# A change to a kernel

A Trainium2 kernel in raw Bass. Each change is traced through the code before it is run; then its result is given, and at the end why.

## The inputs

From the reference program:

~~~python
kernel_name = 'mk_prb_d2_jaxref_r8_26be14'
~~~

The reference program's inputs, by name, type and shape:

~~~text
L0_attn_x: float32 [32, 256, 128]
L0_attn_Wq: float32 [128, 128]
L0_attn_bq: float32 [128]
L0_attn_Wk: float32 [128, 128]
L0_attn_bk: float32 [128]
L0_attn_Wv: float32 [128, 128]
L0_attn_bv: float32 [128]
L0_attn_Wo: float32 [128, 128]
L0_attn_bo: float32 [128]
L0_ffn_gate_w: float32 [8, 128]
L0_ffn_wg: float32 [8, 128, 176]
L0_ffn_wu: float32 [8, 128, 176]
L0_ffn_wd: float32 [8, 176, 128]
L0_ffn_swg: float32 [128, 352]
L0_ffn_swu: float32 [128, 352]
L0_ffn_swd: float32 [352, 128]
L1_attn_Wq: float32 [128, 128]
L1_attn_bq: float32 [128]
L1_attn_Wk: float32 [128, 128]
L1_attn_bk: float32 [128]
L1_attn_Wv: float32 [128, 128]
L1_attn_bv: float32 [128]
L1_attn_Wu: float32 [128, 128]
L1_attn_bu: float32 [128]
L1_attn_Wo: float32 [128, 128]
L1_attn_bo: float32 [128]
L1_attn_scale: float32 [128]
L1_ffn_w_router: float32 [8, 128]
L1_ffn_w1: float32 [8, 128, 512]
L1_ffn_b1: float32 [8, 512]
L1_ffn_w2: float32 [8, 512, 128]
L1_ffn_b2: float32 [8, 128]
~~~

## The kernel

This version passes the check below. Parts that the changes do not touch are left out, as marked.

~~~python
from collections import deque
from contextlib import ExitStack
import concourse.bass as bass
import numpy as np
from concourse import mybir
from concourse.alu_op_type import AluOpType as ALU
F32 = mybir.dt.float32
I32 = mybir.dt.int32
BF16 = mybir.dt.bfloat16
ACT = mybir.ActivationFunctionType
AX = mybir.AxisListType.X
P = 128
B, S, C = 32, 256, 128
TOK = B * S
NT = TOK // P
GT = 4
NG = NT // GT
ST = 16
NS = NT // ST
gps = ST // GT
E = 8
K = 2
SLOTS = 512
SUB = SLOTS // P
NTILES = (K * TOK - E) // SLOTS + E
REGION = TOK + SLOTS
DUMMY = E * REGION
NDUMMY = NTILES - K * TOK // SLOTS
ROW = C + 2
TRASH = K * TOK
NPAD = E + NDUMMY
H0, D0 = 16, 8
H1, D1 = 8, 16
HEADS32 = 32 // D1
# ... lines 35 to 37 left out
FS = 352
FSC = [(0, 128), (128, 128), (256, 96)]
F1 = 512
NC1 = F1 // P
W0COLS = 2 * F0P + 2 * C
W1COLS = F1 + NC1 * C + NC1 + C
LN_EPS = 1e-5
RMS_EPS = 1e-8
GATE_EPS = 1e-20
BIG = 3.0e38
# ... lines 48 to 60 left out
    at, cols = {}, 0
# ... lines 62 to 64 left out
    return np.concatenate([b.astype(np.float32) for b in blocks.values()], axis=1), at
def return_addresses():
    token = np.arange(NT)[None, :] * P + np.arange(P)[:, None]
    return np.stack([token + k * TOK for k in range(K)], axis=1).astype(np.int32)
def padding_addresses():
    n = np.arange(NPAD * SUB).reshape(1, NPAD, SUB)
    return (TRASH + n * P + np.arange(P).reshape(P, 1, 1)).astype(np.int32)
class Line:
    def __init__(self, engine, sem):
        self.e, self.sem, self.n, self.met = engine, sem, 0, {}
    def need(self, *marks):
        for sem, n in marks:
            if self.met.get(sem.name, 0) < n:
                self.e.wait_ge(sem, n)
                self.met[sem.name] = n
    def did(self, ins):
        self.n += 1
        ins.then_inc(self.sem, 1)
        return (self.sem, self.n)
class Arrival:
    def __init__(self, sem):
        self.sem, self.n = sem, 0
    def by(self, ins):
        self.n += 16
        ins.then_inc(self.sem, 16)
        return (self.sem, self.n)
    @property
    def all(self):
        return (self.sem, self.n)
class Slot:
    def __init__(self, ap, arrival=None):
        self.ap, self.freed, self.arrival = ap, (), arrival
class Ring:
    def __init__(self, slots):
        self.free = deque(slots)
    def has(self, n):
        return len(self.free) >= n
    def take(self):
        return self.free.popleft()
    def give(self, slot, *marks):
        slot.freed = marks
        self.free.append(slot)
class Lane:
    def __init__(self, works, depth, gap=1):
        self.works, self.depth, self.gap, self.since, self.active = deque(works), depth, gap, gap, []
    def turn(self):
        self.since += 1
        if self.works and len(self.active) < self.depth and self.since >= self.gap and self.works[0][0]():
            self.active.append(self.works.popleft()[1])
            self.since = 0
        self.active = [w for w in self.active if next(w, "done") != "done"]
        return bool(self.works or self.active)
def emit(*lanes, until=None):
    for _ in range(20000):
        going = [lane.turn() for lane in lanes]
        if not any(going) or (until is not None and not (until.works or until.active)):
            return
    raise AssertionError("the lanes wait for each other")
def build(nc, t, out):
    const_np, at = constants()
    with ExitStack() as ctx:
        def sb(name, shape, dt=F32):
            return ctx.enter_context(nc.sbuf_tensor(name, shape, dt))
        def sem(name):
            return ctx.enter_context(nc.semaphore(name))
        pe = Line(nc.tensor, sem("pe_done"))
        dve = Line(nc.vector, sem("dve_done"))
        act = Line(nc.scalar, sem("act_done"))
        pool = Line(nc.gpsimd, sem("pool_done"))
        sp = Line(nc.sync, sem("sp_done"))
        sp_e, act_e, dve_e, pe_e, pool_e = sp.e, act.e, dve.e, pe.e, pool.e
        sent = nc.dram_tensor("sent", (DUMMY + NDUMMY * SLOTS, ROW), F32, kind="Internal").ap()
        padding = nc.dram_tensor("padding", (E * SLOTS, ROW), F32, kind="Internal").ap()
        back = nc.dram_tensor("back", (TRASH + NPAD * SLOTS, C), F32, kind="Internal").ap()
        X = sb("X", [P, NT, C])
# ... lines 140 to 142 left out
        w_attn0 = sb("w_attn0", [P, 4 * C])
        w_attn1 = sb("w_attn1", [P, 5 * C])
        w_shared = sb("w_shared", [P, 2 * FS + 3 * C])
        gates = sb("gates", [P, 2 * E])
        cols = sb("cols", [P, 5])
        bo1 = sb("bo1", [P, C])
        ones_bf = sb("ones_bf", [P, P], BF16)
        before_bf = sb("before_bf", [P, P], BF16)
        bq0p1 = sb("bq0p1", [P, 1])
        pad_addresses = sb("pad_addresses", [P, NPAD, SUB], I32)
        def const(name):
            a, n = at[name]
            return consts[:, a:a + n]
        ident = const("ident")
        banks = [Slot(ctx.enter_context(nc.psum_tensor(f"bank{i}", [P, 512], F32))) for i in range(8)]
        psum = Ring(banks)
        def ring(name, n, shape, dt=F32, dma=False):
            return Ring([Slot(sb(f"{name}{i}", shape, dt), Arrival(sem(f"{name}{i}_dma")) if dma else None)
                         for i in range(n)])
        rows_ring = ring("rows", 2, [P, ST, K, ROW], dma=True)
        big = ring("big", 15, [P, 512])
        bigger = ring("bigger", 3, [P, 4 * 2 * C])
        brow_slot = bigger.free[0]
        brow = brow_slot.ap[0:1, 0:5 * C]
        x_in = t["x"].rearrange("(n p) c -> p n c", p=P)
        x_arrival = [Arrival(sem(f"x{s}_dma")) for s in range(NS)]
        const_arrival = Arrival(sem("const_dma"))
        weight_arrival = Arrival(sem("weight_dma"))
        x_here = []
        def load_x(s):
            a = x_arrival[s]
            for h in range(2):
                j = ST * s + 8 * h
                a.by(sp_e.dma_start(X[:, j:j + 8, :], x_in[:, j:j + 8, :]))
            x_here.append(a.all)
        load_x(0)
        for dst, src in ((consts[:], t["consts"]), (addresses[:], t["addresses"]), (pad_addresses[:], t["pad_addresses"]), (gates[:], t["gates"]),
                         (cols[:], t["cols"]), (brow, t["brow"])):
            const_arrival.by(act_e.dma_start(dst, src))
        consts_here = const_arrival.all
        for dst, src in ((w_attn0[:], t["w_attn0"]), (w_attn1[:], t["w_attn1"]),
                         (w_shared[:], t["w_shared"]), (bo1[:], t["bo1"])):
            weight_arrival.by(act_e.dma_start(dst, src))
        weights_here = weight_arrival.all
        for s in range(1, NS):
            load_x(s)
        dve.did(dve_e.memset(ones_bf[:], 1.0))
        dve.need(consts_here)
        dve.did(dve_e.tensor_copy(before_bf[:], const("before")))
        dve.did(dve_e.tensor_scalar(bq0p1[:], cols[:, 0:1], 1.0, None, ALU.add))
        F32R = mybir.dt.float32r
        brow_hi, brow_lo, ones_r = sb("brow_hi", [1, 5 * C], F32R), sb("brow_lo", [1, 5 * C], F32R), sb("ones_r", [1, P], F32R)
        m = dve.did(dve_e.tensor_copy(brow_hi[:], brow))
        dve.need(m)
        dve.did(dve_e.tensor_tensor(brow_lo[:], brow, brow_hi[:].bitcast(F32), ALU.subtract))
        brow_slot.freed = (dve.did(dve_e.tensor_scalar(ones_r[:], brow[:, 0:P], 0.0, 1.0, ALU.mult, ALU.add)),)
        dve.need(weights_here)
        wo1s = w_attn1[:, 4 * C:5 * C]
        made = dve.did(dve_e.tensor_scalar(wo1s, w_attn1[:, 4 * C:5 * C], cols[:, 3:4], 0.5, ALU.mult, ALU.mult))
        pe.need(consts_here, weights_here, made)
        act.need(consts_here, weights_here, made)
# ... lines 204 to 215 left out
        pads_slot.freed = (pads_kept,)
# ... lines 217 to 222 left out
        R1 = [sb(f"gatev{i}", [P, ST]) for i in range(10)]
        slot_i = [sb(f"slot{k}", [P, 2, ST], I32) for k in range(K)]
        scan = [sb(f"scan{i}", [P, 8 + ST, E]) for i in range(2)]
        base = [sb(f"base{i}", [P, E]) for i in range(2)]
        counts_8 = sb("counts_8", [1, 6, 8 + E])
        counts_i = sb("counts_i", [1, 2, E], I32)
        table_i = [sb(f"table_i{n}", [1, 2, NTILES], I32) for n in range(2)]
        starts_i = [sb(f"starts_i{n}", [1, E], I32) for n in range(2)]
        for i in range(2):
            scans_zero = dve.did(dve_e.memset(scan[i][:], 0.0))
        counts_zero = dve.did(dve_e.memset(counts_8[:], 0.0))
        dve.need(scans_zero, counts_zero)
        def inverse_root(out, v, add, scratch, v_ready, state):
            a, y, z = (scratch[:, i, :] for i in range(3))
            dve.need(v_ready)
            m = dve.did(dve_e.tensor_scalar(a, v, add, None, ALU.add))
            dve.need(m)
            m = dve.did(dve_e.tensor_scalar(z.bitcast(I32), a.bitcast(I32), 1, None, ALU.logical_shift_right))
            dve.need(m)
            m = dve.did(dve_e.tensor_scalar(y.bitcast(I32), z.bitcast(I32), -1.0, float(0x5F3759DF), ALU.mult, ALU.add))
            for i in range(4):
                if i % 2:
                    yield
                dve.need(m)
                m = dve.did(dve_e.tensor_tensor(z, y, y, ALU.mult))
                dve.need(m)
                m = dve.did(dve_e.scalar_tensor_tensor(z, z, -0.5, a, ALU.mult, ALU.mult))
                dve.need(m)
                m = dve.did(dve_e.scalar_tensor_tensor(out if i == 3 else y, z, 1.5, y, ALU.add, ALU.mult))
            state["root"] = m
        def normalise(layer, s, state):
            while not rows_ring.has(1):
                yield
# ... lines 256 to 299 left out
        def route(layer, s, state):
# ... lines 301 to 310 left out
            L = logits.ap[:, 0:ST * E].rearrange("p (a b) -> p a b", b=E)
            score, m1, m2, less, tmp, place, tmp2 = (r[:] for r in R8)
            def over_e(a):
                return a.unsqueeze(2).to_broadcast([P, ST, E])
            def over_j(a):
                return a.unsqueeze(1).to_broadcast([P, ST, E])
            best, second, z, p1, p2, den, w1, w2, e2, sl = (r[:] for r in R1)
            def v(ins):
                m = dve.did(ins)
                dve.need(m)
                return m
# ... lines 322 to 381 left out
            state["routed"][s] = (placed, filled, state["copied"][s])
        def send(layer, s, state):
            rows = state["rows"][s]
            pool.need(*state["routed"][s])
            for j in range(ST):
                for k in range(K):
                    m = rows.arrival.by(pool_e.indirect_dma_start(
                        out=sent, out_offset=bass.IndirectOffsetOnAxis(ap=slot_i[k][:, s % 2, j:j + 1], axis=0),
                        in_=rows.ap[:, j, k, :], in_offset=None))
                yield
            state["sent"][s % 2] = m
            rows_ring.give(rows, m)
        def plan(layer, state):
            last = base[NS % 2]
            scratch = bigger.take()
            dve.need(*scratch.freed)
            table_8 = scratch.ap[0:1, 0:2 * NTILES * E].rearrange("p (a b c) -> p a b c", a=2, b=NTILES)
            table_f = scratch.ap[0:1, 2 * NTILES * E:(2 * E + 5) * NTILES].rearrange("p (a b) -> p a b", b=NTILES)
            def v(ins):
                m = dve.did(ins)
                dve.need(m)
                return m
            n, up, c0, c1, nt, _ = (counts_8[:, i, 8:] for i in range(6))
            v(dve_e.tensor_copy(starts_i[layer][:], last[0:1, :]))
            v(dve_e.tensor_tensor(n, last[0:1, :], const("regions")[0:1, :], ALU.subtract))
            v(dve_e.tensor_scalar(counts_i[:, 0, :], n, float(SLOTS - 1), None, ALU.add))
            v(dve_e.tensor_scalar(counts_i[:, 1, :], counts_i[:, 0, :], SLOTS.bit_length() - 1, None,
                                  ALU.logical_shift_right))
            v(dve_e.tensor_copy(nt, counts_i[:, 1, :]))
            v(dve_e.tensor_copy(c0, nt))
            for i, d in enumerate((1, 2, 4)):
                a, b = 2 + i % 2, 2 + (i + 1) % 2
                v(dve_e.tensor_tensor(counts_8[:, b, 8:], counts_8[:, a, 8:], counts_8[:, a, 8 - d:8 + E - d], ALU.add))
            ends = counts_8[:, 3, 8:]
            tiles = const("tiles")[0:1, :]
            past, mine = table_8[:, 0, :, :], table_8[:, 1, :, :]
            shape = [1, NTILES, E]
            v(dve_e.tensor_tensor(past, tiles.unsqueeze(2).to_broadcast(shape),
                                  ends.unsqueeze(1).to_broadcast(shape), ALU.is_ge))
            v(dve_e.tensor_tensor(mine, past, nt.unsqueeze(1).to_broadcast(shape), ALU.mult))
            f = [table_f[:, i, :] for i in range(5)]
            v(dve_e.tensor_reduce(f[0], past, AX, ALU.add))
            v(dve_e.tensor_reduce(f[1], mine, AX, ALU.add))
            v(dve_e.tensor_tensor(f[2], tiles, f[1], ALU.subtract))
            v(dve_e.tensor_scalar(f[3], f[0], float(REGION), None, ALU.mult))
            v(dve_e.scalar_tensor_tensor(f[4], f[2], float(SLOTS), f[3], ALU.mult, ALU.add))
            v(dve_e.tensor_copy(table_i[layer][:, 1, :], f[4]))
            m = v(dve_e.tensor_scalar(table_i[layer][:, 0, :], f[0], float(E - 1), None, ALU.min))
            bigger.give(scratch, m)
            sp.need(m, pads_kept)
            for e in range(E):
                r = sp_e.value_load(starts_i[layer][0:1, e:e + 1], min_val=0, max_val=DUMMY - SLOTS)
                pad_arrival.by(sp_e.dma_start(sent[bass.ds(r, SLOTS), :].rearrange("(s p) c -> p s c", p=P),
                                              padding[e * SLOTS:(e + 1) * SLOTS, :].rearrange("(s p) c -> p s c", p=P)))
                yield
        def add_bias(o, a, b):
            pe_e.matmul(o, ones_r[:], brow_hi[:, a:b], start=False, stop=False)
            return pe_e.matmul(o, ones_r[:], brow_lo[:, a:b], start=False, stop=True)
        def attention0(g, state):
# ... lines 441 to 474 left out
                def half(s):
                    return s.ap[:, c0:c1].rearrange("p (a b) -> p a b", b=C)
# ... lines 477 to 539 left out
            state["X_after"][g] = m
        def shared(g, state):
            xg = xT[:, GT * g:GT * g + GT, :].rearrange("p a b -> p (a b)")
            pe.need(state["xT_ready"][g])
            h = []
            for c0, n in FSC:
                while not (psum.has(2) and big.has(2)):
                    yield
                gate, up = psum.take(), psum.take()
                pe.need(*gate.freed)
                m_g = pe.did(pe_e.matmul(gate.ap[0:n, :], w_shared[:, c0:c0 + n], xg, start=True, stop=True))
                pe.need(*up.freed)
                m_u = pe.did(pe_e.matmul(up.ap[0:n, :], w_shared[:, FS + c0:FS + c0 + n], xg, start=True, stop=True))
                s, hc = big.take(), big.take()
                act.need(m_g, *s.freed)
                m = act.did(act_e.activation(s.ap[0:n, :], gate.ap[0:n, :], ACT.Silu))
                psum.give(gate, m)
                dve.need(m, m_u, *hc.freed)
                m = dve.did(dve_e.tensor_tensor(hc.ap[0:n, :], s.ap[0:n, :], up.ap[0:n, :], ALU.mult))
                psum.give(up, m)
                big.give(s, m)
                h.append((hc, m, n))
                yield
            state["xT_free"][g] = (m_u,)
            while not psum.has(1):
                yield
            y = psum.take()
            pe.need(*y.freed, *(m for _, m, _ in h))
            for i in range(GT):
                for c, (hc, _, n) in enumerate(h):
                    m = pe_e.matmul(y.ap[:, i * C:(i + 1) * C], hc.ap[0:n, i * P:(i + 1) * P],
                                    w_shared[0:n, 2 * FS + c * C:2 * FS + (c + 1) * C], start=(c == 0), stop=(c == 2))
            m = pe.did(m)
            for hc, _, _ in h:
                big.give(hc, m)
            xr = X[:, GT * g:GT * g + GT, :].rearrange("p a b -> p (a b)")
            dve.need(m, state["X_after"][g])
            m = dve.did(dve_e.tensor_tensor(xr, xr, y.ap[:], ALU.add))
            psum.give(y, m)
            state["X_last"][g] = m
        stage = ring("stage", 3, [P, max(W0COLS, W1COLS)], dma=True)
        tile_in = ring("tile_in", 4, [P, SUB, ROW], dma=True)
        tile_out = ring("tile_out", 3, [P, SUB, C], dma=True)
        return_marks = {}
        def fetch(layer, n, state):
            while not (stage.has(1) and tile_in.has(1)):
                yield
            w, r = stage.take(), tile_in.take()
            if n == 0:
                sp.need(*state["sent"], pad_arrival.all)
            ncols = (W0COLS, W1COLS)[layer]
            e = sp_e.value_load(table_i[layer][0:1, 0, n:n + 1], min_val=0, max_val=E - 1)
            first = sp_e.value_load(table_i[layer][0:1, 1, n:n + 1], min_val=0, max_val=DUMMY + (NDUMMY - 1) * SLOTS)
            sp.need(*r.freed)
            r_here = r.arrival.by(sp_e.dma_start(
                r.ap[:], sent[bass.ds(first, SLOTS), :].rearrange("(s p) c -> p s c", p=P)))
            sp.need(*w.freed)
            w_here = w.arrival.by(sp_e.dma_start(
                w.ap[:, 0:ncols], t[f"experts{layer}"][bass.ds(e, 1), :, :].rearrange("a p n -> p (a n)")))
            state["fetched"][n] = (w, r, w_here, r_here)
        def expert_tile(layer, n, state):
# ... lines 601 to 608 left out
            x = big.take()
            x_eng = (dve, act)[layer == 0]
            x_eng.need(m, *x.freed)
            if layer == 0:
                x_ready = act.did(act_e.activation(x.ap[:], bank.ap[:], ACT.Copy))
            else:
                x_ready = dve.did(dve_e.tensor_copy(x.ap[:], bank.ap[:]))
            psum.give(bank, x_ready)
            yield
            pe.need(w_here, x_ready)
            h = []
            if layer == 0:
                while not (psum.has(3) and big.has(4)):
                    yield
                gate, up, tail = psum.take(), psum.take(), psum.take()
                pe.need(*gate.freed)
                m_g = pe.did(pe_e.matmul(gate.ap[:], w.ap[:, 0:P], x.ap[:], start=True, stop=True))
                pe.need(*up.freed)
                m_u = pe.did(pe_e.matmul(up.ap[:], w.ap[:, F0P + 64:2 * F0P], x.ap[:], start=True, stop=True))
# ... lines 628 to 642 left out
            else:
# ... lines 644 to 646 left out
                for c in range(NC1):
# ... lines 648 to 653 left out
                    act.need(m, w_here, *hc.freed)
                    m1 = act.did(act_e.activation(hc.ap[:], z.ap[:], ACT.Gelu, bias=w.ap[:, b1 + c:b1 + c + 1]))
                    psum.give(z, m1)
                    h.append((hc, m1, P))
                    if c % 2 == 1 and c < NC1 - 1:
                        yield
                big.give(x, m)
            yield
            while not (psum.has(1) and tile_out.has(1)):
                yield
            y = psum.take()
            pe.need(*y.freed, *(m for _, m, _ in h))
            for i in range(SUB):
                for c, (hc, _, k) in enumerate(h):
                    m = pe_e.matmul(y.ap[:, i * C:(i + 1) * C], hc.ap[0:k, i * P:(i + 1) * P],
                                    w.ap[0:k, down + c * C:down + (c + 1) * C], start=(c == 0), stop=(c == len(h) - 1))
            m_y = pe.did(m)
# ... lines 671 to 694 left out
        def collect(g, state):
            while not joined.has(K):
                yield
            sp.need(*return_marks.values())
            parts = []
            for k in range(K):
                part = joined.take()
                sp.need(*part.freed)
                rows = slice(k * TOK + g * GT * P, k * TOK + (g + 1) * GT * P)
                parts.append((part, part.arrival.by(sp_e.dma_start(
                    part.ap[:], back[rows, :].rearrange("(s p) c -> p s c", p=P)))))
            yield
            xr = X[:, GT * g:GT * g + GT, :]
            for part, here in parts:
                while g not in state["X_before"]:
                    yield
                dve.need(here, state["X_before"][g])
                m = dve.did(dve_e.tensor_tensor(xr, xr, part.ap[:], ALU.add))
                joined.give(part, m)
                state["X_before"][g] = m
            state["X_done"][g] = m
        joined = ring("joined", 4, [P, GT, C], dma=True)
        def attention1(g, state):
            xg = xT[:, GT * g:GT * g + GT, :]
            flat = xg.rearrange("p a b -> p (a b)")
            ready, mine = [], {}
            while not (big.has(6) and bigger.has(1) and psum.has(4)):
                yield
            q, k, kh = big.take(), big.take(), [big.take() for _ in range(HEADS32)]
            vu = bigger.take()
            pe.need(state["xT_ready"][g])
            for c, dst in ((0, q), (1, k)):
                bank, e = psum.take(), big.take()
                pe.need(*bank.freed)
                m = pe.did(pe_e.matmul(bank.ap[:], w_attn1[:, c * C:(c + 1) * C], flat, start=True, stop=True))
                act.need(m, *e.freed)
                m = act.did(act_e.activation(e.ap[:], bank.ap[:], ACT.Exp, bias=cols[:, 1 + c:2 + c]))
                dve.need(m)
                m = dve.did(dve_e.tensor_scalar(e.ap[:], e.ap[:], 1.0, -1.0, ALU.min, ALU.add))
                dve.need(m, *dst.freed)
                m = dve.did(dve_e.scalar_tensor_tensor(dst.ap[:], bank.ap[:], cols[:, 1 + c:2 + c], e.ap[:], ALU.add, ALU.max))
                psum.give(bank, m)
                big.give(e, m)
                ready.append(m)
                yield
            q_ready, k_ready = ready
            vu_ready = []
            for h in range(2):
                while not (psum.has(1) and big.has(1)):
                    yield
                bank, th = psum.take(), big.take()
                pe.need(*bank.freed)
                for i in range(2):
                    o = bank.ap[:, 2 * C * i:2 * C * (i + 1)]
                    pe_e.matmul(o, xg[:, 2 * h + i, :], w_attn1[:, 2 * C:4 * C], start=True, stop=False)
                    m = add_bias(o, 3 * C, 5 * C)
                m = pe.did(m)
                act.need(m, *th.freed)
                m = act.did(act_e.activation(th.ap[:], bank.ap[:], ACT.Tanh, scale=0.5))
                dve.need(m, *vu.freed)
                m = dve.did(dve_e.scalar_tensor_tensor(vu.ap[:, 512 * h:512 * (h + 1)], th.ap[:], 1.0, bank.ap[:], ALU.add, ALU.mult))
                psum.give(bank, m)
                big.give(th, m)
                vu_ready.append(m)
                if h == 0:
                    kh_ready = []
                    for s in range(HEADS32):
                        act.need(k_ready, *kh[s].freed)
                        kh_ready.append(act.did(act_e.activation(kh[s].ap[:], k.ap[:], ACT.Copy, scale=const("parity")[:, s:s + 1])))
                yield
            while not (psum.has(1) and small2.has(1)):
                yield
            bank = psum.take()
            pe.need(k_ready, *bank.freed)
            for h in range(2):
                m = pe_e.transpose(bank.ap[:, h * P:(h + 1) * P], k.ap[:, 2 * h * P:(2 * h + 1) * P], ident)
            m = pe.did(m)
            k_tok = small2.take()
            act.need(m, *k_tok.freed)
            k_tok_ready = act.did(act_e.activation(k_tok.ap[:], bank.ap[:, 0:2 * P], ACT.Copy))
            psum.give(bank, k_tok_ready)
            big.give(k, m)
            yield
            while not (psum.has(1) and small2.has(1)):
                yield
            kv_bank = psum.take()
            pe.need(k_tok_ready, *vu_ready, *kv_bank.freed)
            for h in range(2):
                m = pe_e.matmul(kv_bank.ap[:, h * P:(h + 1) * P], k_tok.ap[:, h * P:(h + 1) * P], vu.ap[:, 512 * h:512 * h + C],
                                start=True, stop=True)
            m = pe.did(m)
            small2.give(k_tok, m)
            kv = small2.take()
            dve.need(m, *kv.freed)
            kv_ready = dve.did(dve_e.tensor_tensor(kv.ap[:].rearrange("p (a b) -> p a b", b=P),
                                                   kv_bank.ap[:, 0:2 * P].rearrange("p (a b) -> p a b", b=P),
                                                   const("heads1").unsqueeze(1).to_broadcast([P, 2, P]), ALU.mult))
            psum.give(kv_bank, kv_ready)
            yield
            while not (psum.has(3) and big.has(2)):
                yield
            att_bank = psum.take()
            def energies(h, j):
# ... lines 798 to 812 left out
                else:
# ... lines 814 to 816 left out
                    pool.need(m)
                    blocks = energy.ap[:].rearrange("p (a b) -> p a b", b=P)
                    m = pool.did(pool_e.affine_select(out=blocks, in_=blocks, pattern=[[0, 4], [1, P]], compare_op=ALU.is_ge,
                                                      fill=0.0, base=0, channel_multiplier=-1))
                return energy, m
            def gather(h, j, energy, masked):
                pe.need(masked)
                for i in range(2):
                    for s in range(HEADS32):
                        head = HEADS32 * j + s
                        o, v0 = (2 * h + i) * C + head * D1, 512 * h + 256 * i + head * D1
                        m = pe_e.matmul(att_bank.ap[:, o:o + D1], energy.ap[:, (2 * i + s) * P:(2 * i + s + 1) * P],
                                        vu.ap[:, v0:v0 + D1], start=False, stop=(h == 1 and i == 1 and head == H1 - 1),
                                        skip_group_check=True)
                m = pe.did(m)
                big.give(energy, m)
                return m
            pending = []
            for h in range(2):
                for j in range(H1 // HEADS32):
                    while not (psum.has(1) and big.has(1)):
                        yield
                    pending.append((h, j, *energies(h, j)))
                    if h == 0 and j == 0:
                        pe.need(kv_ready, *att_bank.freed)
                        for b in range(2):
                            tile = 2 * b + 1
                            m = pe_e.matmul(att_bank.ap[:, tile * C:(tile + 1) * C], q.ap[:, tile * P:(tile + 1) * P],
                                            kv.ap[:, b * P:(b + 1) * P], start=(b == 0), stop=False, skip_group_check=True)
                        small2.give(kv, pe.did(m))
                    yield
                    if len(pending) > 1:
                        m = gather(*pending.pop(0))
            while pending:
                m = gather(*pending.pop(0))
            att_done = m
            big.give(q, m)
            for s in kh:
                big.give(s, m)
            while not (big.has(2) and sums.has(1)):
                yield
            sq, uo, ss = big.take(), big.take(), sums.take()
            act.need(att_done, *sq.freed, *ss.freed)
            for i in range(GT):
                m_sq = act.did(act_e.activation(sq.ap[:, i * C:(i + 1) * C], att_bank.ap[:, i * C:(i + 1) * C], ACT.Square,
                                                accum_out=ss.ap[:, 3, i:i + 1]))
            big.give(sq, m_sq)
            dve.need(m_sq, *uo.freed)
            m = dve.did(dve_e.tensor_tensor(uo.ap[:].rearrange("p (a b) -> p a b", b=C),
                                            att_bank.ap[:].rearrange("p (a b) -> p a b", b=C),
                                            vu.ap[:].rearrange("p (a b) -> p a b", b=2 * C)[:, :, C:2 * C], ALU.mult))
            psum.give(att_bank, m, m_sq)
            bigger.give(vu, m)
            uo_ready = m
            tot = ss.ap[:, 3, :]
            yield from inverse_root(ss.ap[:, 4, :], tot, 0.0, ss.ap[:, 0:3, :], m_sq, mine)
            dve.need(mine["root"])
            m = dve.did(dve_e.tensor_tensor(ss.ap[:, 0, :], tot, ss.ap[:, 4, :], ALU.mult))
            dve.need(m)
            m = dve.did(dve_e.tensor_scalar(ss.ap[:, 1, :], ss.ap[:, 0, :], float(C) ** -0.5, RMS_EPS, ALU.mult, ALU.add))
            dve.need(m)
            inv_ready = dve.did(dve_e.reciprocal(ss.ap[:, 5, :], ss.ap[:, 1, :]))
            yield
            while not (psum.has(1) and big.has(1)):
                yield
            bank = psum.take()
            pe.need(uo_ready, *bank.freed)
            for i in range(GT):
                m = pe_e.transpose(bank.ap[:, i * P:(i + 1) * P], uo.ap[:, i * C:(i + 1) * C], ident)
            m = pe.did(m)
            big.give(uo, m)
            uoT = big.take()
            act.need(m, *uoT.freed)
            m = act.did(act_e.activation(uoT.ap[:], bank.ap[:], ACT.Copy))
            psum.give(bank, m)
            yield
            while not psum.has(1):
                yield
            y = psum.take()
            pe.need(m, *y.freed)
            for i in range(GT):
                m = pe_e.matmul(y.ap[:, i * C:(i + 1) * C], uoT.ap[:, i * P:(i + 1) * P], wo1s, start=True, stop=True)
            m_y = pe.did(m)
            big.give(uoT, m_y)
            xr = X[:, GT * g:GT * g + GT, :]
            dve.need(state["X_done"][g], state["rows_read"][g])
            m = dve.did(dve_e.tensor_tensor(xr, xr, bo1[:].unsqueeze(1).to_broadcast([P, GT, C]), ALU.add))
            dve.need(m, m_y, inv_ready)
            for i in range(GT):
                m = dve.did(dve_e.scalar_tensor_tensor(X[:, GT * g + i, :], y.ap[:, i * C:(i + 1) * C], ss.ap[:, 5, i:i + 1],
                                                       X[:, GT * g + i, :], ALU.mult, ALU.add))
            psum.give(y, m)
            sums.give(ss, m)
            state["X_after"][g] = m
        small2 = ring("small2", 5, [P, 2 * P])
        sums = ring("sums", 3, [P, 6, GT])
        def new_state(**kw):
            return {"rows": {}, "rows_read": {}, "copied": {}, "routed": {}, "xT_ready": {}, "xT_free": {}, "X_done": {},
                    "X_after": {}, "X_last": {}, "sent": [None, None], "fetched": {}} | kw
        def when(d, *keys):
            return lambda: all(x in d for x in keys)
        def always():
            return True
        def lanes_of(layer, L, attention, attention_depth):
            return [
                Lane([(when(L["xT_ready"], g), attention(g, L)) for g in range(NG)], attention_depth, 2),
                Lane([(always, normalise(layer, s, L)) for s in range(NS)], 1),
                Lane([(when(L["xT_ready"], *range(s * gps, (s + 1) * gps)), route(layer, s, L)) for s in range(NS)], 1),
                Lane([(when(L["routed"], s), send(layer, s, L)) for s in range(NS)], 1),
            ]
        def fetches(layer, L):
            return Lane([(always, fetch(layer, n, L)) for n in range(NTILES)], 1)
        def experts(layer, L, gap):
            return Lane([(when(L["fetched"], n), expert_tile(layer, n, L)) for n in range(NTILES)], 3, gap)
        L0 = new_state(X_done={g: x_here[g // gps] for g in range(NG)})
        emit(*lanes_of(0, L0, attention0, 3))
        late = 3
        planned = Lane([(always, plan(0, L0))], 1)
        early_shared = Lane([(always, shared(g, L0)) for g in range(3)], 1)
        emit(planned, early_shared, fetches_0 := fetches(0, L0), until=early_shared)
        emit(planned, fetches_0, experts(0, L0, 3), Lane([(always, shared(g, L0)) for g in range(3, NG - late)], 1, 12))
        L1 = new_state(xT_free=L0["xT_free"], X_before=L0["X_last"])
        emit(Lane([(always, shared(g, L0)) for g in range(NG - late, NG)], 1),
             Lane([(always, collect(g, L1)) for g in range(NG)], 2, 2),
             *lanes_of(1, L1, attention1, 3))
        planned, fetches_1 = Lane([(always, plan(1, L1))], 1), fetches(1, L1)
        emit(planned, fetches_1, experts(1, L1, 3))
        out_arrival = Arrival(sem("out_dma"))
        y_out = out.rearrange("(n p) c -> p n c", p=P)
        L2 = new_state(X_before=L1["X_after"])
        def finish(g, state):
            yield from collect(g, state)
            act.need(state["X_done"][g])
            out_arrival.by(act_e.dma_start(y_out[:, GT * g:GT * g + GT, :], X[:, GT * g:GT * g + GT, :]))
        emit(Lane([(always, finish(g, L2)) for g in range(NG)], 2))
        act.need(out_arrival.all)
def kernel(**inputs):
# ... lines 954 to 956 left out
    def padded(a, n):
        return np.concatenate([a, np.zeros((*a.shape[:-1], n - a.shape[-1]), a.dtype)], axis=-1)
    def padded_rows(a, n):
        return np.concatenate([a, np.zeros((*a.shape[:-2], n - a.shape[-2], a.shape[-1]), a.dtype)], axis=-2)
# ... lines 961 to 965 left out
    b2 = np.broadcast_to(i["L1_ffn_b2"][:, None, :], (E, P, C))
    experts1 = np.concatenate([i["L1_ffn_w1"], w2, b1, b2], axis=2)
    swd = padded_rows(i["L0_ffn_swd"], 3 * P)
    arrays = {
        "x": i["L0_attn_x"].reshape(TOK, C),
        "consts": constants()[0],
        "addresses": return_addresses(),
        "pad_addresses": padding_addresses(),
        "gates": np.concatenate([i["L0_ffn_gate_w"].T, i["L1_ffn_w_router"].T], axis=1),
        "cols": np.stack([i["L0_attn_bq"], i["L1_attn_bq"], i["L1_attn_bk"], i["L1_attn_scale"], i["L1_attn_scale"]], axis=1),
        "brow": np.concatenate([i["L0_attn_bk"], i["L0_attn_bv"], i["L0_attn_bo"], i["L1_attn_bv"], i["L1_attn_bu"]])[None, :],
        "w_attn0": np.concatenate([i[f"L0_attn_W{n}"].T for n in "qkvo"], axis=1),
        "w_attn1": np.concatenate([i[f"L1_attn_W{n}"].T for n in "qkvuo"], axis=1),
        "w_shared": np.concatenate([i["L0_ffn_swg"], i["L0_ffn_swu"], swd[0:P], swd[P:2 * P], swd[2 * P:3 * P]], axis=1),
        "bo1": np.broadcast_to(i["L1_attn_bo"][None, :], (P, C)),
        "experts0": experts0,
        "experts1": experts1,
    }
    nc = bacc.Bacc("TRN2", target_bir_lowering=False, num_devices=1)
    feed, t = {}, {}
    for name, a in arrays.items():
        a = np.ascontiguousarray(a)
        feed[f"in_{name}"] = a
        t[name] = nc.dram_tensor(f"in_{name}", a.shape, mybir.dt.from_np(a.dtype), kind="ExternalInput").ap()
    out = nc.dram_tensor("out", (TOK, C), F32, kind="ExternalOutput").ap()
# ... lines 991 to 994 left out
~~~

## The check

Each version is built for the chip and then run in the instruction-level simulator with its race detector on. The run must end, and the outputs must be finite and agree with the reference within bounds. A version can fail by a data race, a semaphore race, a deadlock, NaN or inf, wrong values, a read of memory that it has not written, or a refusal by the build. The simulator fills memory that was never written with NaN and refuses most reads of bytes that still belong to an earlier tile.

## Change 1, to the kernel above

~~~diff
--- before.py
+++ after.py
@@ -105,14 +105,16 @@
         slot.freed = marks
         self.free.append(slot)
 class Lane:
-    def __init__(self, works, depth, gap=1):
+    def __init__(self, works, depth, gap=1, young_first=False):
+        self.step = -1 if young_first else 1
         self.works, self.depth, self.gap, self.since, self.active = deque(works), depth, gap, gap, []
     def turn(self):
         self.since += 1
         if self.works and len(self.active) < self.depth and self.since >= self.gap and self.works[0][0]():
             self.active.append(self.works.popleft()[1])
             self.since = 0
-        self.active = [w for w in self.active if next(w, "done") != "done"]
+        going = [w for w in self.active[::self.step] if next(w, "done") != "done"]
+        self.active = going[::self.step]
         return bool(self.works or self.active)
 def emit(*lanes, until=None):
     for _ in range(20000):
@@ -147,6 +149,7 @@
         cols = sb("cols", [P, 5])
         bo1 = sb("bo1", [P, C])
         ones_bf = sb("ones_bf", [P, P], BF16)
+        ones = sb("ones", [P, 1])
         before_bf = sb("before_bf", [P, P], BF16)
         bq0p1 = sb("bq0p1", [P, 1])
         pad_addresses = sb("pad_addresses", [P, NPAD, SUB], I32)
@@ -161,9 +164,10 @@
                          for i in range(n)])
         rows_ring = ring("rows", 2, [P, ST, K, ROW], dma=True)
         big = ring("big", 15, [P, 512])
-        bigger = ring("bigger", 3, [P, 4 * 2 * C])
-        brow_slot = bigger.free[0]
-        brow = brow_slot.ap[0:1, 0:5 * C]
+        stage = ring("stage", 3, [P, max(W0COLS, W1COLS)], dma=True)
+        v_heads = ring("v_heads", 3, [P, HEADS32, GT, C])
+        brow_slot = stage.free[0]
+        brow = brow_slot.ap[0:1, 0:4 * C]
         x_in = t["x"].rearrange("(n p) c -> p n c", p=P)
         x_arrival = [Arrival(sem(f"x{s}_dma")) for s in range(NS)]
         const_arrival = Arrival(sem("const_dma"))
@@ -187,11 +191,12 @@
         for s in range(1, NS):
             load_x(s)
         dve.did(dve_e.memset(ones_bf[:], 1.0))
+        dve.did(dve_e.memset(ones[:], 1.0))
         dve.need(consts_here)
         dve.did(dve_e.tensor_copy(before_bf[:], const("before")))
         dve.did(dve_e.tensor_scalar(bq0p1[:], cols[:, 0:1], 1.0, None, ALU.add))
         F32R = mybir.dt.float32r
-        brow_hi, brow_lo, ones_r = sb("brow_hi", [1, 5 * C], F32R), sb("brow_lo", [1, 5 * C], F32R), sb("ones_r", [1, P], F32R)
+        brow_hi, brow_lo, ones_r = sb("brow_hi", [1, 4 * C], F32R), sb("brow_lo", [1, 4 * C], F32R), sb("ones_r", [1, P], F32R)
         m = dve.did(dve_e.tensor_copy(brow_hi[:], brow))
         dve.need(m)
         dve.did(dve_e.tensor_tensor(brow_lo[:], brow, brow_hi[:].bitcast(F32), ALU.subtract))
@@ -228,6 +233,10 @@
         counts_i = sb("counts_i", [1, 2, E], I32)
         table_i = [sb(f"table_i{n}", [1, 2, NTILES], I32) for n in range(2)]
         starts_i = [sb(f"starts_i{n}", [1, E], I32) for n in range(2)]
+        half_bu = sb("half_bu", [P, 1])
+        dve.did(dve_e.tensor_scalar(half_bu[:], cols[:, 4:5], 0.5, None, ALU.mult))
+        for slot in v_heads.free:
+            slot.freed = (pool.did(pool_e.memset(slot.ap[:], 0.0)),)
         for i in range(2):
             scans_zero = dve.did(dve_e.memset(scan[i][:], 0.0))
         counts_zero = dve.did(dve_e.memset(counts_8[:], 0.0))
@@ -393,7 +402,7 @@
             rows_ring.give(rows, m)
         def plan(layer, state):
             last = base[NS % 2]
-            scratch = bigger.take()
+            scratch = stage.take()
             dve.need(*scratch.freed)
             table_8 = scratch.ap[0:1, 0:2 * NTILES * E].rearrange("p (a b c) -> p a b c", a=2, b=NTILES)
             table_f = scratch.ap[0:1, 2 * NTILES * E:(2 * E + 5) * NTILES].rearrange("p (a b) -> p a b", b=NTILES)
@@ -427,7 +436,7 @@
             v(dve_e.scalar_tensor_tensor(f[4], f[2], float(SLOTS), f[3], ALU.mult, ALU.add))
             v(dve_e.tensor_copy(table_i[layer][:, 1, :], f[4]))
             m = v(dve_e.tensor_scalar(table_i[layer][:, 0, :], f[0], float(E - 1), None, ALU.min))
-            bigger.give(scratch, m)
+            stage.give(scratch, m)
             sp.need(m, pads_kept)
             for e in range(E):
                 r = sp_e.value_load(starts_i[layer][0:1, e:e + 1], min_val=0, max_val=DUMMY - SLOTS)
@@ -577,7 +586,6 @@
             m = dve.did(dve_e.tensor_tensor(xr, xr, y.ap[:], ALU.add))
             psum.give(y, m)
             state["X_last"][g] = m
-        stage = ring("stage", 3, [P, max(W0COLS, W1COLS)], dma=True)
         tile_in = ring("tile_in", 4, [P, SUB, ROW], dma=True)
         tile_out = ring("tile_out", 3, [P, SUB, C], dma=True)
         return_marks = {}
@@ -614,6 +622,7 @@
             else:
                 x_ready = dve.did(dve_e.tensor_copy(x.ap[:], bank.ap[:]))
             psum.give(bank, x_ready)
+            yield
             yield
             pe.need(w_here, x_ready)
             h = []
@@ -659,6 +668,7 @@
                         yield
                 big.give(x, m)
             yield
+            yield
             while not (psum.has(1) and tile_out.has(1)):
                 yield
             y = psum.take()
@@ -718,10 +728,10 @@
             xg = xT[:, GT * g:GT * g + GT, :]
             flat = xg.rearrange("p a b -> p (a b)")
             ready, mine = [], {}
-            while not (big.has(6) and bigger.has(1) and psum.has(4)):
+            while not (big.has(6) and v_heads.has(1) and psum.has(4)):
                 yield
             q, k, kh = big.take(), big.take(), [big.take() for _ in range(HEADS32)]
-            vu = bigger.take()
+            v = v_heads.take()
             pe.need(state["xT_ready"][g])
             for c, dst in ((0, q), (1, k)):
                 bank, e = psum.take(), big.take()
@@ -738,30 +748,43 @@
                 ready.append(m)
                 yield
             q_ready, k_ready = ready
-            vu_ready = []
-            for h in range(2):
-                while not (psum.has(1) and big.has(1)):
-                    yield
-                bank, th = psum.take(), big.take()
-                pe.need(*bank.freed)
-                for i in range(2):
-                    o = bank.ap[:, 2 * C * i:2 * C * (i + 1)]
-                    pe_e.matmul(o, xg[:, 2 * h + i, :], w_attn1[:, 2 * C:4 * C], start=True, stop=False)
-                    m = add_bias(o, 3 * C, 5 * C)
-                m = pe.did(m)
-                act.need(m, *th.freed)
-                m = act.did(act_e.activation(th.ap[:], bank.ap[:], ACT.Tanh, scale=0.5))
-                dve.need(m, *vu.freed)
-                m = dve.did(dve_e.scalar_tensor_tensor(vu.ap[:, 512 * h:512 * (h + 1)], th.ap[:], 1.0, bank.ap[:], ALU.add, ALU.mult))
-                psum.give(bank, m)
-                big.give(th, m)
-                vu_ready.append(m)
-                if h == 0:
-                    kh_ready = []
-                    for s in range(HEADS32):
-                        act.need(k_ready, *kh[s].freed)
-                        kh_ready.append(act.did(act_e.activation(kh[s].ap[:], k.ap[:], ACT.Copy, scale=const("parity")[:, s:s + 1])))
-                yield
+            while not (psum.has(1) and big.has(1)):
+                yield
+            bank, th = psum.take(), big.take()
+            pe.need(*bank.freed)
+            for i in range(GT):
+                o = bank.ap[:, C * i:C * (i + 1)]
+                pe_e.matmul(o, xg[:, i, :], w_attn1[:, 2 * C:3 * C], start=True, stop=False)
+                m = add_bias(o, 3 * C, 4 * C)
+            m = pe.did(m)
+            act.need(m, *th.freed)
+            m = act.did(act_e.activation(th.ap[:], bank.ap[:], ACT.Tanh, scale=0.5))
+            dve.need(m, *v.freed)
+            for s in range(HEADS32):
+                dst, t_s, z_s = (a.rearrange("p (n s d) -> p n s d", s=HEADS32, d=D1)[:, :, s, :]
+                                 for a in (v.ap[:, s, :, :].rearrange("p i c -> p (i c)"), th.ap[:], bank.ap[:]))
+                m = dve.did(dve_e.scalar_tensor_tensor(dst, t_s, 1.0, z_s, ALU.add, ALU.mult))
+            psum.give(bank, m)
+            big.give(th, m)
+            v_ready = m
+            kh_ready = []
+            for s in range(HEADS32):
+                act.need(k_ready, *kh[s].freed)
+                kh_ready.append(act.did(act_e.activation(kh[s].ap[:], k.ap[:], ACT.Copy, scale=const("parity")[:, s:s + 1])))
+            yield
+            while not (psum.has(1) and big.has(2)):
+                yield
+            bank, th, u = psum.take(), big.take(), big.take()
+            pe.need(*bank.freed)
+            m = pe.did(pe_e.matmul(bank.ap[:], w_attn1[:, 3 * C:4 * C], flat, start=True, stop=True))
+            act.need(m, *th.freed, *u.freed)
+            act.did(act_e.activation(th.ap[:], bank.ap[:], ACT.Tanh, bias=half_bu[:], scale=0.5))
+            m = act.did(act_e.activation(u.ap[:], bank.ap[:], ACT.Identity, bias=cols[:, 4:5]))
+            psum.give(bank, m)
+            dve.need(m)
+            u_ready = dve.did(dve_e.scalar_tensor_tensor(u.ap[:], th.ap[:], 1.0, u.ap[:], ALU.add, ALU.mult))
+            big.give(th, u_ready)
+            yield
             while not (psum.has(1) and small2.has(1)):
                 yield
             bank = psum.take()
@@ -778,10 +801,11 @@
             while not (psum.has(1) and small2.has(1)):
                 yield
             kv_bank = psum.take()
-            pe.need(k_tok_ready, *vu_ready, *kv_bank.freed)
+            pe.need(k_tok_ready, v_ready, *kv_bank.freed)
             for h in range(2):
-                m = pe_e.matmul(kv_bank.ap[:, h * P:(h + 1) * P], k_tok.ap[:, h * P:(h + 1) * P], vu.ap[:, 512 * h:512 * h + C],
-                                start=True, stop=True)
+                for s in range(HEADS32):
+                    m = pe_e.matmul(kv_bank.ap[:, h * P:(h + 1) * P], k_tok.ap[:, h * P:(h + 1) * P], v.ap[:, s, 2 * h, :],
+                                    start=(s == 0), stop=(s == HEADS32 - 1))
             m = pe.did(m)
             small2.give(k_tok, m)
             kv = small2.take()
@@ -823,11 +847,10 @@
                 pe.need(masked)
                 for i in range(2):
                     for s in range(HEADS32):
-                        head = HEADS32 * j + s
-                        o, v0 = (2 * h + i) * C + head * D1, 512 * h + 256 * i + head * D1
-                        m = pe_e.matmul(att_bank.ap[:, o:o + D1], energy.ap[:, (2 * i + s) * P:(2 * i + s + 1) * P],
-                                        vu.ap[:, v0:v0 + D1], start=False, stop=(h == 1 and i == 1 and head == H1 - 1),
-                                        skip_group_check=True)
+                        tile = 2 * h + i
+                        m = pe_e.matmul(att_bank.ap[32 * j:32 * j + 32, tile * P:(tile + 1) * P],
+                                        v.ap[:, s, tile, 32 * j:32 * j + 32], energy.ap[:, (2 * i + s) * P:(2 * i + s + 1) * P],
+                                        start=False, stop=(h == 1 and i == 1 and s == HEADS32 - 1), skip_group_check=True)
                 m = pe.did(m)
                 big.give(energy, m)
                 return m
@@ -841,8 +864,8 @@
                         pe.need(kv_ready, *att_bank.freed)
                         for b in range(2):
                             tile = 2 * b + 1
-                            m = pe_e.matmul(att_bank.ap[:, tile * C:(tile + 1) * C], q.ap[:, tile * P:(tile + 1) * P],
-                                            kv.ap[:, b * P:(b + 1) * P], start=(b == 0), stop=False, skip_group_check=True)
+                            m = pe_e.matmul(att_bank.ap[:, tile * P:(tile + 1) * P], kv.ap[:, b * P:(b + 1) * P],
+                                            q.ap[:, tile * P:(tile + 1) * P], start=(b == 0), stop=False, skip_group_check=True)
                         small2.give(kv, pe.did(m))
                     yield
                     if len(pending) > 1:
@@ -853,23 +876,27 @@
             big.give(q, m)
             for s in kh:
                 big.give(s, m)
-            while not (big.has(2) and sums.has(1)):
-                yield
-            sq, uo, ss = big.take(), big.take(), sums.take()
-            act.need(att_done, *sq.freed, *ss.freed)
+            v_heads.give(v, m)
+            while not (big.has(2) and sums.has(1) and psum.has(1)):
+                yield
+            sq, uo, ss, bank = big.take(), big.take(), sums.take(), psum.take()
+            act.need(att_done, *sq.freed)
+            m_sq = act.did(act_e.activation(sq.ap[:], att_bank.ap[:], ACT.Square))
+            dve.need(att_done, u_ready, *uo.freed)
+            uo_ready = dve.did(dve_e.tensor_tensor(uo.ap[:], att_bank.ap[:], u.ap[:], ALU.mult))
+            psum.give(att_bank, uo_ready, m_sq)
+            big.give(u, uo_ready)
+            yield
+            pe.need(m_sq, *bank.freed)
             for i in range(GT):
-                m_sq = act.did(act_e.activation(sq.ap[:, i * C:(i + 1) * C], att_bank.ap[:, i * C:(i + 1) * C], ACT.Square,
-                                                accum_out=ss.ap[:, 3, i:i + 1]))
-            big.give(sq, m_sq)
-            dve.need(m_sq, *uo.freed)
-            m = dve.did(dve_e.tensor_tensor(uo.ap[:].rearrange("p (a b) -> p a b", b=C),
-                                            att_bank.ap[:].rearrange("p (a b) -> p a b", b=C),
-                                            vu.ap[:].rearrange("p (a b) -> p a b", b=2 * C)[:, :, C:2 * C], ALU.mult))
-            psum.give(att_bank, m, m_sq)
-            bigger.give(vu, m)
-            uo_ready = m
+                m = pe_e.matmul(bank.ap[:, i:i + 1], sq.ap[:, i * P:(i + 1) * P], ones[:], start=True, stop=True)
+            m = pe.did(m)
+            big.give(sq, m)
             tot = ss.ap[:, 3, :]
-            yield from inverse_root(ss.ap[:, 4, :], tot, 0.0, ss.ap[:, 0:3, :], m_sq, mine)
+            dve.need(m, *ss.freed)
+            m = dve.did(dve_e.tensor_copy(tot, bank.ap[:, 0:GT]))
+            psum.give(bank, m)
+            yield from inverse_root(ss.ap[:, 4, :], tot, 0.0, ss.ap[:, 0:3, :], m, mine)
             dve.need(mine["root"])
             m = dve.did(dve_e.tensor_tensor(ss.ap[:, 0, :], tot, ss.ap[:, 4, :], ALU.mult))
             dve.need(m)
@@ -877,27 +904,14 @@
             dve.need(m)
             inv_ready = dve.did(dve_e.reciprocal(ss.ap[:, 5, :], ss.ap[:, 1, :]))
             yield
-            while not (psum.has(1) and big.has(1)):
-                yield
-            bank = psum.take()
-            pe.need(uo_ready, *bank.freed)
+            while not psum.has(1):
+                yield
+            y = psum.take()
+            pe.need(uo_ready, *y.freed)
             for i in range(GT):
-                m = pe_e.transpose(bank.ap[:, i * P:(i + 1) * P], uo.ap[:, i * C:(i + 1) * C], ident)
-            m = pe.did(m)
-            big.give(uo, m)
-            uoT = big.take()
-            act.need(m, *uoT.freed)
-            m = act.did(act_e.activation(uoT.ap[:], bank.ap[:], ACT.Copy))
-            psum.give(bank, m)
-            yield
-            while not psum.has(1):
-                yield
-            y = psum.take()
-            pe.need(m, *y.freed)
-            for i in range(GT):
-                m = pe_e.matmul(y.ap[:, i * C:(i + 1) * C], uoT.ap[:, i * P:(i + 1) * P], wo1s, start=True, stop=True)
+                m = pe_e.matmul(y.ap[:, i * C:(i + 1) * C], uo.ap[:, i * P:(i + 1) * P], wo1s, start=True, stop=True)
             m_y = pe.did(m)
-            big.give(uoT, m_y)
+            big.give(uo, m_y)
             xr = X[:, GT * g:GT * g + GT, :]
             dve.need(state["X_done"][g], state["rows_read"][g])
             m = dve.did(dve_e.tensor_tensor(xr, xr, bo1[:].unsqueeze(1).to_broadcast([P, GT, C]), ALU.add))
@@ -927,14 +941,14 @@
         def fetches(layer, L):
             return Lane([(always, fetch(layer, n, L)) for n in range(NTILES)], 1)
         def experts(layer, L, gap):
-            return Lane([(when(L["fetched"], n), expert_tile(layer, n, L)) for n in range(NTILES)], 3, gap)
+            return Lane([(when(L["fetched"], n), expert_tile(layer, n, L)) for n in range(NTILES)], 3, gap, young_first=True)
         L0 = new_state(X_done={g: x_here[g // gps] for g in range(NG)})
         emit(*lanes_of(0, L0, attention0, 3))
         late = 3
         planned = Lane([(always, plan(0, L0))], 1)
         early_shared = Lane([(always, shared(g, L0)) for g in range(3)], 1)
         emit(planned, early_shared, fetches_0 := fetches(0, L0), until=early_shared)
-        emit(planned, fetches_0, experts(0, L0, 3), Lane([(always, shared(g, L0)) for g in range(3, NG - late)], 1, 12))
+        emit(planned, fetches_0, experts(0, L0, 2), Lane([(always, shared(g, L0)) for g in range(3, NG - late)], 1, 12))
         L1 = new_state(xT_free=L0["xT_free"], X_before=L0["X_last"])
         emit(Lane([(always, shared(g, L0)) for g in range(NG - late, NG)], 1),
              Lane([(always, collect(g, L1)) for g in range(NG)], 2, 2),
@@ -972,8 +986,8 @@
         "addresses": return_addresses(),
         "pad_addresses": padding_addresses(),
         "gates": np.concatenate([i["L0_ffn_gate_w"].T, i["L1_ffn_w_router"].T], axis=1),
-        "cols": np.stack([i["L0_attn_bq"], i["L1_attn_bq"], i["L1_attn_bk"], i["L1_attn_scale"], i["L1_attn_scale"]], axis=1),
-        "brow": np.concatenate([i["L0_attn_bk"], i["L0_attn_bv"], i["L0_attn_bo"], i["L1_attn_bv"], i["L1_attn_bu"]])[None, :],
+        "cols": np.stack([i["L0_attn_bq"], i["L1_attn_bq"], i["L1_attn_bk"], i["L1_attn_scale"], i["L1_attn_bu"]], axis=1),
+        "brow": np.concatenate([i["L0_attn_bk"], i["L0_attn_bv"], i["L0_attn_bo"], i["L1_attn_bv"]])[None, :],
         "w_attn0": np.concatenate([i[f"L0_attn_W{n}"].T for n in "qkvo"], axis=1),
         "w_attn1": np.concatenate([i[f"L1_attn_W{n}"].T for n in "qkvuo"], axis=1),
         "w_shared": np.concatenate([i["L0_ffn_swg"], i["L0_ffn_swu"], swd[0:P], swd[P:2 * P], swd[2 * P:3 * P]], axis=1),
~~~

### Trace

1. The diff in order.
- `Lane`: `young_first` steps the active works in reverse.
- `ones` [P,1] is new. `bigger` goes, `stage` moves up, and `v_heads` (3 slots, [P,2,4,128]) is new.
- `brow` moves to `stage` slot 0 with 4C columns, and brow_hi and brow_lo shrink.
- `half_bu` is new, and Pool memsets the `v_heads` slots.
- `plan` takes its scratch from `stage`.
- `expert_tile` gains two yields, and the expert gap for layer 0 becomes 2.
- `attention1`: V is split by head parity, U becomes feature-major, and kv accumulates over s. Attention output is transposed to [feature, token]. Square sums go through a matmul with `ones`, and the output transpose goes.
- Host: `cols[:,4]` becomes bu, and `brow` loses bu.

2. `Lane.turn`. `self.active[::-1]` is stepped and the survivors are reversed again, so [old, mid, young] stays in that order. With step 1 nothing changes. Lane order alters the issue order and which ring slots a worker takes; the waits still come from `need`. Closed by `self.active = going[::self.step]`.

3. `stage` as scratch. NTILES = (16384-8)//512+8 = 39, so the tables need 21*39 = 819 columns. W1COLS is 512+512+4+128 = 1156, so they fit. `scratch = stage.take()` has no `has` test. In layer 0 `planned` is stepped before `fetches_0`, and all three slots are free. In layer 1 the previous `emit` calls have drained the expert lane. The give comes before plan's first yield, and fetch does `sp.need(*w.freed)`. The brow slot is freed by a DVE mark after its last read (`ones_r`). Left-out expert lines return the weight slots and cannot be checked.

4. Could omitted lines still name `bigger`, or use `cols[:, 4:5]` as scale? attention0 and lines 204 to 222 are partly absent, so this stays undecided. Every printed use of `bigger` is replaced, and the printed scale use is `cols[:, 3:4]`.

5. New constants. `ones` is written by DVE before `made`, and `pe.need(consts_here, weights_here, made)` covers it. `half_bu` is written by DVE after `dve.need(consts_here)`. ACT reads it after `act.need(k_ready, ...)`, a later count on the same DVE semaphore. Closed.

6. V. Pool zeroes a slot, then `dve.need(m, *v.freed)` waits for that mark. The view "p (n s d)" with s=2, d=16 gives n=16. For s=0 features 0..15 of each 32 are filled, for s=1 features 16..31. Are stale values possible on reuse? Each reuse writes the same positions and the others stay zero. The slot returns with the last gather mark, and the kv matmuls precede that on PE. Closed.

7. U. The product of w_attn1[:,3C:4C] with `flat` is [C, 512]. ACT writes th = tanh(0.5z+0.5bu) and u = z+bu, both after `act.need(m, *th.freed, *u.freed)`. DVE waits for the Identity and combines them in SBUF. Only ACT reads that bank. The factor 2 is met by the 0.5 in `wo1s`. Closed.

8. kv. For h=0, s=0 starts and s=1 adds; for h=1 likewise. The start for h=1 clears bits only, after group h=0 has finished. Tile 2h matches the old `512*h`. Result [kfeature, vfeature] is then masked. Values agree.

9. Attention bank. First trip: b=0 writes tile 1 over 128 partitions with start=True, and b=1 writes tile 3. The Trainium skill's page on PSUM says such a start clears bits over the whole bank in the quadrants written, so all four. Gather h=0, j=0, i=0: s=0 overwrites partitions 0..31, columns 0..127, and s=1 adds. For i=1 both add to the kv term. A middle trip, j=2, writes partitions 64..95; the last, h=1, j=3, writes 96..127 of tiles 2 and 3. A j never touches another quadrant, so no foreign bits are set. Operands are v [key,32] and energy [key,query], giving [32,query]. Closed.

10. Rings. After k is returned a worker holds q, two kh and u: 4 of 15 big slots, where it held 3. Three workers with one pending energy each would hold 15 and stall. Can that be reached? Entering energies requires `big.has(2)`. With two workers at 5 and the third at 4, only one slot is free, so the third cannot enter, and the others go on with `big.has(1)`. Closed for these workers; normalise, route and energies are partly left out.

11. After the gathers the bank has two readers:
`act.need(att_done, *sq.freed)` then Square of `att_bank.ap[:]`;
`dve.need(att_done, u_ready, *uo.freed)` then `tensor_tensor(uo.ap[:], att_bank.ap[:], u.ap[:], ALU.mult)`.
The removed lines had `dve.need(m_sq, *uo.freed)`, which held DVE until ACT's last read. Does another mark order them now? att_done is PE's, u_ready is DVE's own and earlier, and uo.freed belongs to a prior user of the slot. None of them is m_sq. ACT waits on nothing that DVE does here either. `psum.give(att_bank, uo_ready, m_sq)` guards only the next user.

12. Both instructions therefore become ready on the same att_done and cover all 128 partitions and 512 columns of one bank. The Trainium skill's PSUM page states that a ScalarE read and a VectorE read of one bank and quadrant together raise PSUM_COLLISION, reads against reads included, and that colliding readers mostly get wrong data. No arbitration protects them. Nothing orders the pair in any of the 16 groups, so it is a bank conflict.

13. The rest. PE needs m_sq before reading sq, and four N=1 matmuls fill columns 0..3. Each is a complete single group. DVE copies them after `dve.need(m, *ss.freed)`, and inverse_root waits on that copy. The output matmul needs uo_ready and uses uo as [feature, token], so no transpose is needed. `big.give(uo, m_y)` follows the last read. Closed.

14. Weighing. Arithmetic, accumulation bits and slot reuse hold in the printed lines. The unordered ACT and DVE reads of `att_bank` in step 11 remain, present on every schedule and met at the first layer 1 group that finishes its gathers. Should the detector ignore read against read, the printed lines would otherwise run. The forecast is a PSUM bank conflict reported as a data race.

Verdict before the run: it fails with a data race (chance of passing: 30 in 100).

### Result

The version failed with a data race.

~~~text
PsumBankConflict: PSUM bank conflict (core 0): Activation READ(bank3) and the earlier DVE READ(bank3) both use PSUM bank 3, partitions 0-31, and nothing orders them: the earlier instruction is DVE instruction #938 and engine Activation is only synchronized with DVE instructions through #937.
Prior Instruction I-7042 : DVE TensorTensor wait:S[pe_done]>=465 out=[dt.float32@big9_set:[[512, 128], [1, 512]]] in=[dt.float32@bank3_set:[[512, 128], [1, 512]], dt.float32@big7_set:[[512, 128], [1, 512]]] op=AluOpType.mult  update:S[dve_done]++1
Current Instruction I-7040 : ACT Activation wait:S[pe_done]>=465 out=[dt.float32@big2_set:[[512, 128], [1, 512]]] in=[dt.float32@bank3_set:[[512, 128], [1, 512]], 0, 1, 0] func=ActivationFunctionType.Square  update:S[act_done]++1
  Fi
~~~

## Trying a fix

Steps 11 and 12 found this. The bank3 pair is `att_bank`: ACT's Square I-7040 and DVE's multiply I-7042, #938, both waiting only for pe_done 465; the print breaks off at "Fi". DVE needs `m_sq` again, already issued. No other printed line repeats the slip.

~~~diff
--- before.py
+++ after.py
@@ -883,5 +883,5 @@
             act.need(att_done, *sq.freed)
             m_sq = act.did(act_e.activation(sq.ap[:], att_bank.ap[:], ACT.Square))
-            dve.need(att_done, u_ready, *uo.freed)
+            dve.need(m_sq, u_ready, *uo.freed)
             uo_ready = dve.did(dve_e.tensor_tensor(uo.ap[:], att_bank.ap[:], u.ap[:], ALU.mult))
             psum.give(att_bank, uo_ready, m_sq)
~~~

The Square waits for `att_done`, so `m_sq` carries the last gather with it and puts the multiply after ACT's read of bank 3. ACT's marks here are issued earlier, so the new wait closes no cycle, and ring counts stay unchanged. The remaining risk is a fault behind the first one, in the left-out lines or in the values of layer 1; the printed arithmetic agrees, so a pass is likely. Chance of passing: 88 in 100.

The patched version passed the check.

The run confirms that `m_sq` in the DVE wait closes the reported conflict, and with the check passed no later fault showed; the patched version was not run on a chip. It is a cure: the multiply starts only after the Square has finished reading the bank. It gives up the overlap of those two instructions, which the change had opened, and no other part of the change.

## Why change 1 failed

The deciding rule, from the PSUM page of the Trainium skill, is that two engines may not access one bank and quadrant at the same time, reads against reads included. Before the change, the DVE multiply's wait for the last Square kept the readers apart. On trn2 the page reports the collision error and mostly wrong data for colliding readers, so a chip is exposed whenever the reads overlap.

The trace in hindsight. The forecast was right. Step 11 decided it, by noting that `dve.need(m_sq, *uo.freed)` was removed and that neither of the two waits includes the mark of the other read; step 12 supplied the read-against-read rule.

Step 10's argument is short, and it covers only the attention workers among themselves: `shared`, which the same `emit` runs for the last three groups of layer 0, also takes slots of `big`. The energies loop itself asks only `big.has(1)` of that ring, but with `psum.has(3)` and `big.has(2)` met no yield lies before the first energy. Inside the loop a worker then always keeps one pending, so it holds at least 5, and a third worker at 4 cannot enter beside two such workers.

The patched version, unchanged there, settles that no such stall occurred in its run. Steps 3, 4 and 10 rested partly on left-out lines.

To carry over. When a change rewrites two readers of one PSUM bank on ScalarE and VectorE, check that something still orders one after the other wherever they share a 32-partition quadrant, even though both only read.
